# A change to a kernel

A Trainium2 kernel in raw Bass. Each change is traced through the code before it is run; then its result is given, and at the end why.

## The inputs

From the reference program:

~~~python
kernel_name = 'mk_conv_preact_d1_conv_nchw256_f8da57'
_drawn_inputs = setup_inputs
def setup_inputs(seed: int = 0):
    np.random.seed(seed)
    _w = jnp.asarray
    def _rec_inputs():
        import jax
        import jax.numpy as jnp
        _gk = jax.random.key(seed)
        x = 7.22e-05 + 1 * jax.random.normal(jax.random.fold_in(_gk, 1), (8, 256, 64, 64), jnp.float32)
        return x
    x = _rec_inputs()
    def _L0_conv_setup():
        import jax, jax.numpy as jnp
        import numpy as np
        H = 8
        DK = 64
        L = 64
        BN_EPS = 1e-05
        def calc_reindexing_tensor(l, Lr):
            x = jnp.arange(l)[:, None, None]
            i = jnp.arange(l)[None, :, None]
            r = jnp.arange(-(Lr - 1), Lr)[None, None, :]
            return ((i - x == r) & (jnp.abs(i - x) <= Lr)).astype(jnp.float32)
        key = jax.random.key(seed)
        ks = jax.random.split(key, 6)
        b, c, x, y = (8, 256, 64, 64)
        dim_hidden = H * DK
        return {'img': jax.random.normal(ks[0], (b, c, x, y), jnp.float32), 'w_qkv': jax.random.normal(ks[1], (dim_hidden * 3, c), jnp.float32) * 0.02, 'w_out': jax.random.normal(ks[2], (c, dim_hidden), jnp.float32) * 0.02, 'b_out': jnp.zeros((c,), jnp.float32), 'rel_rows': jax.random.normal(ks[3], (2 * L - 1, DK), jnp.float32), 'rel_columns': jax.random.normal(ks[4], (2 * L - 1, DK), jnp.float32), 'bn_gamma': jnp.ones((DK,), jnp.float32), 'bn_beta': jnp.zeros((DK,), jnp.float32)}
    _L0_conv_all = _L0_conv_setup()
    _L0_conv_in = {k: v for k, v in _L0_conv_all.items() if k in ('w_qkv', 'w_out', 'b_out', 'rel_rows', 'rel_columns', 'bn_gamma', 'bn_beta', )}
    del _L0_conv_all
    return {
        "x": x,
        "L0_conv_w_qkv": _L0_conv_in["w_qkv"],
        "L0_conv_w_out": _L0_conv_in["w_out"],
        "L0_conv_b_out": _L0_conv_in["b_out"],
        "L0_conv_rel_rows": _L0_conv_in["rel_rows"],
        "L0_conv_rel_columns": _L0_conv_in["rel_columns"],
        "L0_conv_bn_gamma": _L0_conv_in["bn_gamma"],
        "L0_conv_bn_beta": _L0_conv_in["bn_beta"],
    }
def setup_inputs(seed=0):
    import zlib
    import numpy as np
    out = dict(_drawn_inputs(seed))
    spreads = {'L0_conv_b_out': (0.0, 0.8), 'L0_conv_bn_gamma': (1.0, 0.2), 'L0_conv_bn_beta': (0.0, 0.1)}
    factors = {}
    for name, (base, spread) in spreads.items():
        noise = np.random.default_rng([zlib.crc32(name.encode()), seed]).standard_normal(out[name].shape)
        drawn = base * np.exp(spread * noise) if base else spread * noise
        out[name] = jnp.asarray(drawn.astype(out[name].dtype))
    for name, factor in factors.items():
        out[name] = (out[name] * factor).astype(out[name].dtype)
    return out
~~~

## The kernel

This version passes the check below. Parts that the changes do not touch are left out, as marked.

~~~python
from contextlib import ExitStack
import concourse.bass as bass
from concourse import mybir
F32 = mybir.dt.float32
F16 = mybir.dt.float16
ALU = mybir.AluOpType
ACT = mybir.ActivationFunctionType
AX = mybir.AxisListType
P = 128
GN_EPS = 1e-5
BN_EPS = 1e-5
TINY = 1e-30
BANKS = 5
BANK = 512
YST = 2
YB = 4
XB = 2
def attention_kernel(nc, x, w_qkv_t, w_out_t, b_out, rel_rows_t, rel_cols_t, gamma, beta,
                     ident_in, group_in, parity_in, out):
    NB, C, H, W = x.shape
    CC = C // P
    DK = rel_rows_t.shape[0]
    HID = w_out_t.shape[0]
    HP = HID // P
    PIX = H * W
    HALF = W // 2
    NT = NB * HP
    NREL = 2 * W - 1
# ... lines 29 to 31 left out
    q_dram = nc.dram_tensor("q_scratch", (NT, 2, DK, 2, 2, H * HALF), F16, kind="Internal").ap()
    y_dram = nc.dram_tensor("y_scratch", (NT, 2, HALF, 2, DK, H), F32, kind="Internal").ap()
    c_dram = nc.dram_tensor("ctx_scratch", (NT, P, DK), F32, kind="Internal").ap()
    TERMS = ((0, 0), (0, 1), (1, 0))
    KV, Q, SX, YH = 16, 8, 8, 8
    def turn_of(first=False, final=False):
        order = [("kv", 0, i) for i in range(KV)] if first else []
        for hp in range(HP):
# ... lines 40 to 53 left out
    NF = len(loop_turn)
    SHIFT = len(first_turn) - NF
    assert NF % BANKS == 0
    def at(b, key):
        if isinstance(b, int) and b == 0:
            return first_turn.index(key)
        kind, hp, i = key
        order = final_turn if isinstance(b, int) and b == NB - 1 else loop_turn
# ... lines 62 to 64 left out
    with ExitStack() as top:
        def sb(name, shape, dt, c=top):
            return c.enter_context(nc.sbuf_tensor(name, list(shape), dt))
        def ps(name, shape, c=top):
            return c.enter_context(nc.psum_tensor(name, list(shape), F32))
        def sem(name, c=top):
            return c.enter_context(nc.semaphore(name))
        bank = ps("bank", [P, BANKS, BANK])
        ctx_ps = ps("ctx_ps", [P, BANK])
        small_ps = ps("small_ps", [P, BANK])
        gn_ps = ps("gn_ps", [P, BANK])
        scale_all = sb("scale_all", [P, 4], F32)
        inv_all = sb("inv_all", [P, 4], F32)
        factors = sb("factors", [P, 4], F32)
        rc_both = sb("rc_both", [P, P], F16)
        rc_rest = sb("rc_rest", [P, P], F16)
        ones = sb("ones", [P, P], F32)
# ... lines 82 to 94 left out
        with ExitStack() as st, nc.Block() as block:
# ... lines 96 to 107 left out
            def _(sp):
                sp.dma_start(w_f[:, :, :], w_qkv_t.rearrange("(a p) n -> p a n", p=P)).then_inc(s_ld, 16)
                sp.dma_start(wo_f[:, :, :], w_out_t.rearrange("(a p) n -> p a n", p=P)).then_inc(s_ld, 16)
                sp.dma_start(ident[:, :], ident_in[:, :]).then_inc(s_ld, 16)
                sp.dma_start(group[:, :], group_in[:, :]).then_inc(s_ld, 16)
                sp.dma_start(parity[:, :], parity_in[:, :]).then_inc(s_ld, 16)
                for g in range(2):
                    sp.dma_start(rel_in[g * 64:g * 64 + 64, 0, :], rel_rows_t[:, :]).then_inc(s_ld, 16)
                    sp.dma_start(rel_in[g * 64:g * 64 + 64, 1, :], rel_cols_t[:, :]).then_inc(s_ld, 16)
                for c in range(CC):
                    sp.dma_start(x_f[:, c, :], x_chunks[0, c]).then_inc(x_in, 16)
                sp.wait_ge(s_ld, 144)
            @block.gpsimd
            def _(pool):
                pool.wait_ge(s_mx, 4)
                pool.partition_all_reduce(scale_all[:, :], mx[:, :], P, bass.bass_isa.ReduceOp.max).then_inc(s_all, 1)
                pool.memset(minus_half[:, :], -0.5).then_inc(s_all, 1)
            @block.vector
            def _(dve):
                dve.memset(rr_f[:, :], 0.0).then_inc(s_zero, 1)
                dve.memset(rc_rest[:, :], 0.0).then_inc(s_zero, 1)
                dve.memset(ones[:, :], 1.0)
                dve.memset(acc[:, :], 0.0)
                dve.wait_ge(s_ld, 144)
                dve.tensor_tensor(fold[:, :], ident[:, 0:DK], ident[:, DK:P], ALU.add)
                dve.wait_ge(s_zero, 2)
                for g in range(2):
                    s = slice(g * 64, g * 64 + 64)
                    dve.tensor_copy(rr_f[s, g:2 * NREL:2], rel_in[s, 0, :]).then_inc(s_zero, 1)
                dve.wait_ge(s_zero, 4)
                for n, t in enumerate((w_f[:, :, :], rr_f[:, :], rel_in[:, 1, :], wo_f[:, :, :])):
                    axis = AX.XY if n in (0, 3) else AX.X
                    dve.tensor_reduce(mx[:, n:n + 1], t, axis, ALU.max,
                                      apply_absolute_value=True).then_inc(s_mx, 1)
                dve.wait_ge(s_all, 1)
                dve.tensor_scalar(scale_all[:, :], scale_all[:, :], TINY, None, ALU.max).then_inc(s_sc, 1)
                dve.wait_ge(s_sc, 1)
                dve.reciprocal(inv_all[:, :], scale_all[:, :]).then_inc(s_sc, 1)
                dve.tensor_tensor(factors[:, 1:2], scale_all[:, 0:1], scale_all[:, 0:1], ALU.mult).then_inc(s_sc, 1)
                dve.tensor_tensor(factors[:, 2:3], scale_all[:, 0:1], scale_all[:, 2:3], ALU.mult).then_inc(s_sc, 1)
                dve.wait_ge(s_sc, 4)
                dve.tensor_tensor(factors[:, 0:1], scale_all[:, 0:1], inv_all[:, 2:3], ALU.mult).then_inc(s_sc, 1)
                dve.tensor_tensor(factors[:, 1:2], factors[:, 1:2], scale_all[:, 1:2], ALU.mult).then_inc(s_sc, 1)
                dve.tensor_tensor(factors[:, 2:3], factors[:, 2:3], scale_all[:, 3:4], ALU.mult).then_inc(s_sc, 1)
                for k, (src, hi, lo) in enumerate(((w_f[:, :, :], w_hi[:, :, :], w_lo[:, :, :]),
                                                   (rr_f[:, :], rr_hi[:, :], rr_lo[:, :]))):
                    dve.wait_ge(s_hi, k + 1)
                    dve.scalar_tensor_tensor(lo, src, inv_all[:, k:k + 1], hi,
                                             ALU.mult, ALU.subtract).then_inc(s_sc, 1)
                dve.wait_ge(s_hi, 3)
                dve.scalar_tensor_tensor(rc_rest[0:64, 0:NREL], rel_in[0:64, 1, :], inv_all[0:64, 2:3],
                                         rc_both[0:64, 0:NREL], ALU.mult, ALU.subtract).then_inc(s_sc, 1)
                dve.wait_ge(s_sc, 10)
            @block.scalar
            def _(act):
                act.wait_ge(s_sc, 2)
                for k, (src, hi) in enumerate(((w_f[:, :, :], w_hi[:, :, :]), (rr_f[:, :], rr_hi[:, :]),
                                               (rel_in[:, 1, :], rc_both[:, 0:NREL]))):
                    act.activation(hi, src, ACT.Copy, scale=inv_all[:, k:k + 1]).then_inc(s_hi, 1)
        with p1, nc.Block() as block:
# ... lines 168 to 172 left out
            VW = P + 2
# ... lines 174 to 196 left out
            filled = sem("filled", p1)
            hi_done = sem("hi_done", p1)
            freed = sem("freed", p1)
# ... lines 200 to 222 left out
            init = sem("init", p1)
            NXC = 4
            XC = PIX // NXC
            NBN = 16 + 1 + 2 + 2 + 1 + 4 + 2
            def evacuated(b, key):
                return at(b, key) + (BANKS + 1)
# ... lines 229 to 233 left out
            def turns(eng, turn):
                turn(0, first_turn)
                with eng.Fori(1, NB - 1) as b:
                    turn(b, loop_turn)
                turn(NB - 1, final_turn)
# ... lines 239 to 258 left out
                def turn(b, order):
                    if order is not final_turn:
                        sp.wait_ge(x_lo_done, (b + 1) * (CC * NXC))
                        load_x(b + 1)
                    for hp in range(HP):
                        before = order is not first_turn or hp > 0
                        if before:
                            for i in range(4):
                                store_y(b, hp - 1, i)
                            store_context(b * HP + (hp - 1))
                            for i in range(4, YH - 1):
                                store_y(b, hp - 1, i)
                        sp.wait_ge(freed, evacuated(b, ("q", hp, Q - 1)))
                        for part, src in enumerate((q_hi, q_lo)):
                            for g in range(2):
                                sp.dma_start(q_dram[b * HP + hp].rearrange("l d h g n -> l g d h n")[part, g],
                                             src[g * 64:g * 64 + 64, :, :, :, :].rearrange("p h a y x -> p h (a y x)")
                                             ).then_inc(q_st, 16)
                        if before:
                            store_y(b, hp - 1, YH - 1)
                    if order is final_turn:
                        for i in range(YH):
                            store_y(b, HP - 1, i)
                        store_context(b * HP + (HP - 1))
# ... lines 283 to 289 left out
            def _(pe):
# ... lines 291 to 314 left out
                def turn(b, order):
                    for n, (kind, hp, i) in enumerate(order):
                        N = at(b, (kind, hp, i))
# ... lines 318 to 378 left out
                def split_x(nth, piece):
                    act.wait_ge(x_norm, nth * 8 + piece * CC + 1)
                    s = slice(piece * XC, piece * XC + XC)
                    act.activation(x_hi[:, 0, s], x_f[:, 0, s], ACT.Copy).then_inc(x_hi_a, 1)
# ... lines 383 to 443 left out
            def _(dve):
# ... lines 445 to 515 left out
                def turn(b, order):
                    for n, (kind, hp, i) in enumerate(order):
# ... lines 518 to 568 left out
                        for h, j in chain(order, n):
                            th = b * HP + h
                            if j == 2:
                                dve.wait_ge(small, th * 2 + 1)
                                dve.tensor_reduce(colmax[:, :], small_ps[:, 0:P], AX.X, ALU.max,
                                                  negate=True).then_inc(max_done, 1)
                                dve.wait_ge(max_done, th * 3 + 1)
                                dve.tensor_scalar(diag[:, :], ident[:, :], colmax[:, 0:1], None,
                                                  ALU.mult).then_inc(max_done, 1)
                            if j == 5:
                                dve.wait_ge(small, th * 2 + 2)
                                dve.wait_ge(shifted_b, th * 2)
                                dve.tensor_copy(negmax[:, :], small_ps[:, P:2 * P]).then_inc(max_done, 1)
                            if 6 <= j < 8:
                                if j == 6:
# ... lines 584 to 598 left out
            @block.gpsimd
            def _(pool):
                def split_x(nth, j):
                    pool.wait_ge(x_hi_b, nth * NXC + (j + 1))
                    s = slice(j * XC, j * XC + XC)
                    pool.tensor_tensor(x_lo[:, 1, s], x_f[:, 1, s], x_hi[:, 1, s], ALU.subtract).then_inc(x_lo_done, 1)
                def gn_power(nth):
                    pool.wait_ge(bn_done, nth * NBN + 26)
                    pool.tensor_tensor(rstd[:, :], rstd[:, :], minus_half[:, 0:CC], ALU.pow).then_inc(gn_root, 1)
                gn_power(0)
                for j in range(NXC):
                    split_x(0, j)
                def shift(t, j):
                    if j == 2:
                        pool.wait_ge(max_done, t * 3 + 3)
                    kk = k_f[:, 8 * j:8 * j + 8, :]
                    pool.tensor_tensor(kk, kk, negmax[:, :].unsqueeze(1).to_broadcast([P, 8, P]),
                                       ALU.add).then_inc(shifted_b, 1)
                def split_p(t, j):
                    pool.wait_ge(p_hi_done, t * 4 + (j + 1))
                    s = slice(8 * j, 8 * j + 8)
                    pool.tensor_tensor(p_lo[:, s, :], k_f[:, s, :], p_hi[:, s, :],
                                       ALU.subtract).then_inc((p_lo_a, p_lo_b)[j // 2], 1)
                def turn(b, order):
                    for n, (kind, hp, i) in enumerate(order):
                        if (kind, hp, i) == ("yh", 1, YH - 1) and order is not final_turn:
                            gn_power(b + 1)
                        for h, j in chain(order, n):
                            if 6 <= j < 8:
                                shift(b * HP + h, j - 4)
                            if 11 <= j < 15:
                                split_p(b * HP + h, j - 11)
                        if kind == "yh" and hp == HP - 2 and i % 2 == 1 and order is not final_turn:
                            split_x(b + 1, i // 2)
                turns(pool, turn)
        SY, RO, PR = 8, 8, CC * 8
        SY_BEFORE = (0, 0, 0, 0, 1, 3, 5, 8)
        def turn2_of(first=False, final=False):
            order = [("sy", 0, i) for i in range(SY)] if first else []
            for hp in range(HP):
                done = 0
                for i in range(RO):
                    if hp == 0 and not first and i < RO // 2:
                        order += [("pr", -1, CC * (i + RO // 2) + m) for m in range(CC)]
                    if hp == HP - 1 and not final and i >= RO // 2:
                        order += [("pr", 0, CC * (i - RO // 2) + m) for m in range(CC)]
                    if not (final and hp == HP - 1):
                        order += [("sy", hp + 1, j) for j in range(done, SY_BEFORE[i])]
                        done = SY_BEFORE[i]
                    order.append(("ro", hp, i))
                    if final and hp == HP - 1 and i >= 2:
                        order += [("pr", 0, CC * (i - 2) + m) for m in range(CC)]
            return order + ([("pr", 0, u) for u in range(PR - 2 * CC, PR)] if final else [])
        first_turn2, loop_turn2, final_turn2 = turn2_of(first=True), turn2_of(), turn2_of(final=True)
        NF2 = len(loop_turn2)
        SHIFT2 = len(first_turn2) - NF2
        assert NF2 % BANKS == 0
        def at2(b, key):
            if isinstance(b, int) and b == 0:
                return first_turn2.index(key)
            kind, hp, i = key
            order = final_turn2 if isinstance(b, int) and b == NB - 1 else loop_turn2
            if kind == "sy" and hp == 0:
                return b * NF2 + (SHIFT2 + loop_turn2.index((kind, HP, i)) - NF2)
            return b * NF2 + (SHIFT2 + order.index(key))
        def evacuated2(b, key):
            return at2(b, key) + (BANKS + 1)
        def bank_of2(order, n):
            return (n if order is first_turn2 else n + SHIFT2) % BANKS
        def turns2(eng, turn):
            turn(0, first_turn2)
            with eng.Fori(1, NB - 1) as b:
                turn(b, loop_turn2)
            turn(NB - 1, final_turn2)
        YC = 4
        XY = H // YC
        XA = XY // YB
        XS = 4
        DVE_NORM = (2, 3)
        with ExitStack() as p2, nc.Block() as block:
            q2 = sb("q2", [P, 2, 2, 2, H // XB, HALF, XB], F16, p2)
            y_f = sb("y_f", [P, 2, DK, H], F32, p2)
            yb_hi = sb("yb_hi", [P, H // YB, 2, DK, YB], F16, p2)
            yb_lo = sb("yb_lo", [P, H // YB, 2, DK, YB], F16, p2)
            sy_hi = sb("sy_hi", [P, 2, H, W], F16, p2)
            sy_lo = sb("sy_lo", [P, 2, H, W], F16, p2)
            o_hi = sb("o_hi", [P, HP, PIX], F16, p2)
            o_lo = sb("o_lo", [P, HP, PIX], F16, p2)
            wo_hi = sb("wo_hi", [P, HP, C], F16, p2)
            wo_lo = sb("wo_lo", [P, HP, C], F16, p2)
            c_f = sb("c_f", [P, 2, DK], F32, p2)
            cb_both = sb("cb_both", [P, 2, 2, DK], F16, p2)
            cb_rest = sb("cb_rest", [P, 2, 2, DK], F16, p2)
# ... lines 692 to 698 left out
            filled = sem("filled2", p2)
            hi_done = sem("hi_done2", p2)
            freed = sem("freed2", p2)
            const_in = sem("const_in", p2)
            stat = sem("stat", p2)
# ... lines 704 to 712 left out
            yb_hi_done = sem("yb_hi_done", p2)
            yb_lo_done = sem("yb_lo_done", p2)
# ... lines 715 to 719 left out
            def _(sp):
                def load_q(b, hp, c):
                    x0 = c * XY
                    for part in range(2):
                        rows = slice(part * 64, part * 64 + 64)
                        sp.dma_start(q2[rows, hp % 2, :, :, x0 // XB:(x0 + XY) // XB, :, :].rearrange("p h g a y x -> p (h g) (a y x)"),
                                     q_dram[b * HP + hp].rearrange("l d h g n -> l d (h g) n")
                                     [part, :, :, x0 * HALF:(x0 + XY) * HALF]).then_inc(q_in[hp % 2], 16)
                def load_y(b, hp):
                    for h in range(2):
# ... lines 730 to 732 left out
                def load_context(b, hp):
                    for part in range(2):
                        sp.dma_start(c_f[part * 64:part * 64 + 64, :, :],
                                     c_dram[b * HP + hp].rearrange("(h d) e -> d h e", h=2)).then_inc(c_in, 16)
                def load_residual(b, image, u):
                    m, nn = u % CC, u // CC
                    sp.wait_ge(out_st[u % XS], b * (PR // XS * 16) + (image * (PR // XS) + u // XS + 1) * 16)
                    sp.dma_start(x_res[:, u % XS, :], x_chunks[b + image, m][:, nn * BANK:(nn + 1) * BANK]
                                 ).then_inc(x_in[u % XS], 16)
                for s in range(XS):
                    sp.sem_inc(out_st[s], 16)
# ... lines 744 to 751 left out
                load_context(0, 1)
                sp.wait_ge(yb_lo_done, YC)
                load_y(0, 2)
                def turn(b, order):
                    for hp in range(HP):
                        more = order is not final_turn2 or hp + 2 < HP
                        for i in range(RO):
                            if hp == HP - 1 and i in (4, 5) and order is not final_turn2:
                                for m in range(CC):
                                    load_residual(b, 0, XS + CC * (i - 4) + m)
                            if hp == 0 and i < 2 and order is not first_turn2:
                                for m in range(CC):
                                    load_residual(b, -1, PR - XS + CC * i + m)
                            if i % 2 == 1 and more:
                                c = i // 2
                                sp.wait_ge(filled, at2(b, ("ro", hp, i)) + 1)
                                load_q(b, hp + 2, c)
                            if i == RO - 1 and (order is not final_turn2 or hp + 3 < HP):
                                sp.wait_ge(yb_lo_done, (b * HP + (hp + 2)) * YC)
                                load_y(b, hp + 3)
                            if i == 1 and more:
                                sp.wait_ge(cb_lo_done, b * HP + (hp + 2))
                                load_context(b, hp + 2)
                            if hp == HP - 2 and i == 5:
                                if order is first_turn2:
                                    sp.wait_ge(stat, 11)
                                    sp.wait_ge(w_split, 3)
                                for u in range(XS):
                                    load_residual(b, 0, u)
                            if hp == HP - 1 and i == RO - 1 and order is not final_turn2:
                                for u in range(2 * XS, PR - XS):
                                    load_residual(b, 0, u)
                    if order is final_turn2:
                        for u in range(XS, PR):
                            load_residual(b, 0, u)
                turns2(sp, turn)
                for s in range(XS):
                    sp.wait_ge(out_st[s], 16 * (NB * PR // XS + 1))
            @block.tensor
            def _(pe):
                pe.wait_ge(init, 5)
                pe.wait_ge(stat, 1)
                pe.matmul(small_ps[:, 0:2 * DK], ones[:, :], st[:, :, :].rearrange("p s e -> p (s e)"),
                          start=True, stop=True).then_inc(stat_ps, 1)
                def turn(b, order):
                    for n, (kind, hp, i) in enumerate(order):
                        t = b * HP + hp
                        r = bank_of2(order, n)
                        pe.wait_ge(freed, at2(b, (kind, hp, i)) + 1)
                        if kind == "sy":
                            if i == 0:
                                pe.wait_ge(q_in[hp % 2], (b * 2 + (hp // 2 + 1)) * (32 * YC))
                            for j in range(8):
                                y = 8 * i + j
                                for k, table in enumerate((rc_both, rc_rest)):
                                    for h in range(2):
                                        mm = pe.matmul(bank[h * 64:h * 64 + 64, r, j * 64:j * 64 + 64],
                                                       table[:, W - 1 - y:W - 1 - y + 64],
                                                       q2[:, hp % 2, h, y // HALF, :, y % HALF, :],
                                                       start=k == 0, stop=k == 1)
                        elif kind == "ro":
                            if i == 0:
                                pe.wait_ge(cb_lo_done, t + 1)
                                pe.wait_ge(freed, evacuated2(b, ("sy", hp, SY - 1)))
                            if i % 2 == 0:
                                pe.wait_ge(yb_lo_done, t * YC + (i // 2 + 1))
                            both = bank[:, r, :].rearrange("p (a x g y) -> p g a x y", x=XB, g=2, y=HALF)
                            for g in range(2):
                                for k, context in enumerate((cb_both, cb_rest)):
                                    for h in range(2):
                                        pe.matmul(both[h * 64:h * 64 + 64, g], context[:, hp % 2, h, :],
                                                  q2[:, hp % 2, h, g, 4 * i:4 * i + 4, :, :].rearrange("p a y x -> p a x y"),
                                                  start=(g == 0 and k == 0), stop=False, skip_group_check=True)
                            for j in range(8):
                                xx = 8 * i + j
                                for k, (a, m) in enumerate(TERMS):
                                    mm = pe.matmul(bank[:, r, j * 64:j * 64 + 64],
                                                   (yb_hi, yb_lo)[a][:, xx // YB, :, :, xx % YB].rearrange("p h e -> p (h e)"),
                                                   (sy_hi, sy_lo)[m][:, hp % 2, xx, :],
                                                   start=False, stop=(j == 7 and k == 2), skip_group_check=True)
                        else:
                            m, nn = i % CC, i // CC
                            if order is first_turn2 and i == 0:
                                pe.wait_ge(w_split, 3)
                            if hp == 0 and m == 0:
                                pe.wait_ge(freed, evacuated2(b, ("ro", HP - 1, nn)))
                            if hp == -1 and m == 0:
                                pe.wait_ge(freed, b * NF2 + (SHIFT2 + loop_turn2.index(("ro", HP - 1, nn)) - NF2 + BANKS + 1))
                            for h in range(HP):
                                for k, (a, mo) in enumerate(TERMS):
                                    mm = pe.matmul(bank[:, r, :], (wo_hi, wo_lo)[a][:, h, m * P:m * P + P],
                                                   (o_hi, o_lo)[mo][:, h, nn * BANK:(nn + 1) * BANK],
                                                   start=(h == 0 and k == 0), stop=(h == HP - 1 and k == 2))
                        mm.then_inc(filled, 1)
                turns2(pe, turn)
            @block.scalar
            def _(act):
                def split_context(t, hp):
                    act.wait_ge(c_in, t * 32 + 32)
                    act.activation(cb_both[:, hp % 2, :, :], c_f[:, :, :], ACT.Copy).then_inc(cb_hi_done, 1)
                def split_piece(t, hp, c):
                    if isinstance(t, int) and t == 0 and c in DVE_NORM:
                        act.wait_ge(y_norm_b, 2 * (c - DVE_NORM[0]) + 2)
                    else:
                        act.wait_ge(y_norm, t * (2 * YC) + (2 * c + 2))
                    for h in range(2):
                        own = slice(h * 64, h * 64 + 64)
                        o = act.activation(yb_hi[own, c * XA:(c + 1) * XA, h, :, :],
                                           y_f[own, hp % 2, :, c * XY:(c + 1) * XY].rearrange("p e (a x) -> p a e x", x=YB),
                                           ACT.Copy)
                    o.then_inc(yb_hi_done, 1)
                def store(b, image, u):
                    m, nn = u % CC, u // CC
                    act.wait_ge(freed, evacuated2(b, ("pr", image, u)))
                    act.dma_start(out_chunks[b + image, m][:, nn * BANK:(nn + 1) * BANK],
                                  x_res[:, u % XS, :]).then_inc(out_st[u % XS], 16)
                act.dma_start(gam[:, :], gamma.unsqueeze(0).to_broadcast([P, DK])).then_inc(const_in, 16)
                act.dma_start(bet[:, :], beta.unsqueeze(0).to_broadcast([P, DK])).then_inc(const_in, 16)
                act.dma_start(bias[:, :], b_out.rearrange("(c p) -> p c", p=P),
                              allow_slow_non_contiguous=True).then_inc(const_in, 16)
                act.dma_start(wo_f[:, :, :], w_out_t.rearrange("(a p) n -> p a n", p=P)).then_inc(const_in, 16)
                act.wait_ge(const_in, 64)
                split_context(0, 0)
                LATER = 3
                def turn(b, order):
                    for n, (kind, hp, i) in enumerate(order):
                        t = b * HP + hp
                        src = bank[:, bank_of2(order, n), :]
                        if kind == "pr":
                            act.wait_ge(x_in[i % XS], b * (PR // XS * 16) + (hp * (PR // XS) + i // XS + 1) * 16)
                            act.activation(x_res[:, i % XS, :], x_res[:, i % XS, :], ACT.Identity,
                                           bias=bias[:, i % CC:i % CC + 1]).then_inc(hi_done, 1)
                        else:
                            act.wait_ge(filled, at2(b, (kind, hp, i)) + 1)
                        if kind == "sy":
                            act.activation(sy_hi[:, hp % 2, :, 8 * i:8 * i + 8],
                                           src.rearrange("p (y x) -> p x y", y=8), ACT.Copy).then_inc(hi_done, 1)
                            if hp == 0 and i % 2 == 1:
                                split_piece(0, 0, i // 2)
                        elif kind == "ro":
                            act.activation(o_hi[:, hp, i * BANK:(i + 1) * BANK], src, ACT.Copy).then_inc(hi_done, 1)
                            if order is not final_turn2 or hp + 1 < HP:
                                if i == 0:
                                    split_context(t + 1, hp + 1)
                                if i % 2 == 1:
                                    split_piece(t + 1, hp + 1, i // 2)
                        if n >= LATER and order[n - LATER][0] == "pr":
                            store(b, order[n - LATER][1], order[n - LATER][2])
                    if order is final_turn2:
                        for u in range(PR - LATER, PR):
                            store(b, 0, u)
                turns2(act, turn)
            @block.vector
            def _(dve):
                dve.memset(cb_rest[64:128, :, :, :], 0.0).then_inc(init, 1)
                dve.sem_inc(freed, BANKS)
                for k in range(2):
                    o = dve.tensor_scalar(st[:, k, :], fold[:, :], acc[:, k:k + 1], None, ALU.mult)
                o.then_inc(stat, 1)
                dve.wait_ge(const_in, 64)
                dve.wait_ge(stat_ps, 1)
                dve.tensor_scalar(mean[:, :], small_ps[:, 0:DK], 0.5 / NB, None, ALU.mult).then_inc(stat, 1)
                dve.tensor_scalar(var[:, :], small_ps[:, DK:2 * DK], 0.5 / NB, None, ALU.mult).then_inc(stat, 1)
                dve.wait_ge(stat, 3)
                dve.tensor_tensor(y_mul[:, :], mean[:, :], mean[:, :], ALU.mult).then_inc(stat, 1)
                dve.wait_ge(stat, 4)
                dve.tensor_tensor(var[:, :], var[:, :], y_mul[:, :], ALU.subtract).then_inc(stat, 1)
                dve.wait_ge(stat, 5)
                dve.tensor_scalar(var[:, :], var[:, :], factors[:, 1:2], factors[:, 1:2],
                                  ALU.mult, ALU.mult).then_inc(stat, 1)
                dve.wait_ge(stat, 6)
                dve.tensor_scalar(var[:, :], var[:, :], 0.0, BN_EPS, ALU.max, ALU.add).then_inc(stat, 1)
                dve.wait_ge(root, 1)
                dve.tensor_tensor(y_mul[:, :], var[:, :], gam[:, :], ALU.mult).then_inc(stat, 1)
                dve.wait_ge(stat, 8)
                dve.tensor_scalar(y_mul[:, :], y_mul[:, :], factors[:, 1:2], None, ALU.mult).then_inc(stat, 1)
                dve.wait_ge(stat, 9)
                dve.tensor_tensor(mean[:, :], mean[:, :], y_mul[:, :], ALU.mult).then_inc(stat, 1)
                dve.wait_ge(stat, 10)
                dve.tensor_tensor(y_add[:, :], bet[:, :], mean[:, :], ALU.subtract).then_inc(stat, 1)
                def split_context(t, hp):
                    dve.wait_ge(cb_hi_done, t + 1)
                    dve.tensor_tensor(cb_rest[0:64, hp % 2, :, :], c_f[0:64, :, :], cb_both[0:64, hp % 2, :, :],
                                      ALU.subtract).then_inc(cb_lo_done, 1)
                def normalise_first(c):
                    yy = y_f[:, 0, :, c * XY:(c + 1) * XY]
                    dve.wait_ge(stat, 11)
                    dve.wait_ge(y_in[0], 32)
                    dve.tensor_tensor(yy, yy, y_mul[:, :].unsqueeze(2).to_broadcast([P, DK, XY]),
                                      ALU.mult).then_inc(y_norm_b, 1)
                    dve.wait_ge(y_norm_b, 2 * (c - DVE_NORM[0]) + 1)
                    dve.tensor_tensor(yy, yy, y_add[:, :].unsqueeze(2).to_broadcast([P, DK, XY]),
                                      ALU.add).then_inc(y_norm_b, 1)
                def split_piece(t, hp, c):
                    dve.wait_ge(yb_hi_done, t * YC + (c + 1))
                    for h in range(2):
                        own, s = slice(h * 64, h * 64 + 64), slice(c * XA, (c + 1) * XA)
                        o = dve.tensor_tensor(yb_lo[own, s, h, :, :],
                                              y_f[own, hp % 2, :, c * XY:(c + 1) * XY].rearrange("p e (a x) -> p a e x", x=YB),
                                              yb_hi[own, s, h, :, :], ALU.subtract)
                    o.then_inc(yb_lo_done, 1)
                split_context(0, 0)
                def turn(b, order):
                    for n, (kind, hp, i) in enumerate(order):
                        t = b * HP + hp
                        dve.wait_ge(hi_done, at2(b, (kind, hp, i)) + 1)
                        src = bank[:, bank_of2(order, n), :]
                        if kind == "sy":
                            s = slice(8 * i, 8 * i + 8)
                            dve.tensor_tensor(sy_lo[:, hp % 2, :, s], src.rearrange("p (y x) -> p x y", y=8),
                                              sy_hi[:, hp % 2, :, s], ALU.subtract).then_inc(freed, 1)
                            if hp == 0 and i in (3, 5):
                                normalise_first((i + 1) // 2)
                            if hp == 0 and i % 2 == 1:
                                split_piece(0, 0, i // 2)
                        elif kind == "ro":
                            s = slice(i * BANK, (i + 1) * BANK)
                            dve.tensor_tensor(o_lo[:, hp, s], src, o_hi[:, hp, s], ALU.subtract).then_inc(freed, 1)
                            if order is not final_turn2 or hp + 1 < HP:
                                if i == 0:
                                    split_context(t + 1, hp + 1)
                                if i % 2 == 1:
                                    split_piece(t + 1, hp + 1, i // 2)
                            if order is first_turn2 and hp == 0 and i == RO - 1:
                                dve.tensor_scalar(wo_f[:, :, :], wo_f[:, :, :], inv_all[:, 3:4], None,
                                                  ALU.mult).then_inc(w_split, 1)
                                dve.wait_ge(w_split, 1)
                                dve.tensor_copy(wo_hi[:, :, :], wo_f[:, :, :]).then_inc(w_split, 1)
                                dve.wait_ge(w_split, 2)
                                dve.tensor_tensor(wo_lo[:, :, :], wo_f[:, :, :], wo_hi[:, :, :],
                                                  ALU.subtract).then_inc(w_split, 1)
                        else:
                            dve.wait_ge(filled, at2(b, (kind, hp, i)) + 1)
                            dve.scalar_tensor_tensor(x_res[:, i % XS, :], src, factors[:, 2:3],
                                                     x_res[:, i % XS, :], ALU.mult, ALU.add).then_inc(freed, 1)
                turns2(dve, turn)
            @block.gpsimd
            def _(pool):
                for tile in (yb_hi, yb_lo):
                    pool.memset(tile[0:64, :, 1, :, :], 0.0).then_inc(init, 1)
                    pool.memset(tile[64:128, :, 0, :, :], 0.0).then_inc(init, 1)
                pool.wait_ge(stat, 7)
                pool.tensor_tensor(var[:, :], var[:, :], minus_half[:, :], ALU.pow).then_inc(root, 1)
                pool.wait_ge(stat, 11)
                def normalise(b, hp, pieces):
                    t = b * HP + hp
                    pool.wait_ge(y_in[hp % 2], (b * 2 + (hp // 2 + 1)) * 32)
                    for c in pieces:
                        yy = y_f[:, hp % 2, :, c * XY:(c + 1) * XY]
                        pool.tensor_tensor(yy, yy, y_mul[:, :].unsqueeze(2).to_broadcast([P, DK, XY]),
                                           ALU.mult).then_inc(y_norm, 1)
                        pool.wait_ge(y_norm, t * (2 * YC) + (2 * c + 1))
                        pool.tensor_tensor(yy, yy, y_add[:, :].unsqueeze(2).to_broadcast([P, DK, XY]),
                                           ALU.add).then_inc(y_norm, 1)
                normalise(0, 0, range(DVE_NORM[0]))
                pool.wait_ge(y_norm, 2 * DVE_NORM[0])
                pool.sem_inc(y_norm, 2 * len(DVE_NORM))
                for hp in range(1, HP):
                    normalise(0, hp, range(YC))
                with pool.Fori(1, NB) as b:
                    for hp in range(HP):
                        normalise(b, hp, range(YC))
def kernel(x, L0_conv_w_qkv, L0_conv_w_out, L0_conv_b_out, L0_conv_rel_rows, L0_conv_rel_columns,
# ... lines 1015 to 1032 left out
    args = [nc.dram_tensor(n, a.shape, mybir.dt.from_np(a.dtype), kind="ExternalInput").ap()
            for n, a in arrays.items()]
    out = nc.dram_tensor("out", arrays["x"].shape, F32, kind="ExternalOutput").ap()
# ... lines 1036 to 1039 left out
~~~

## The check

Each version is built for the chip and then run in the instruction-level simulator with its race detector on. The run must end, and the outputs must be finite and agree with the reference within bounds. A version can fail by a data race, a semaphore race, a deadlock, NaN or inf, wrong values, a read of memory that it has not written, or a refusal by the build. The simulator fills memory that was never written with NaN and refuses most reads of bytes that still belong to an earlier tile.

## Change 1, to the kernel above

~~~diff
--- before.py
+++ after.py
@@ -11,6 +11,7 @@
 BN_EPS = 1e-5
 TINY = 1e-30
 BANKS = 5
+BANKS2 = 8
 BANK = 512
 YST = 2
 YB = 4
@@ -69,10 +70,9 @@
             return c.enter_context(nc.psum_tensor(name, list(shape), F32))
         def sem(name, c=top):
             return c.enter_context(nc.semaphore(name))
-        bank = ps("bank", [P, BANKS, BANK])
-        ctx_ps = ps("ctx_ps", [P, BANK])
-        small_ps = ps("small_ps", [P, BANK])
-        gn_ps = ps("gn_ps", [P, BANK])
+        bank = ps("bank", [P, BANKS2, BANK])
+        CTX, SMALL, GN = BANKS, BANKS + 1, BANKS + 2
+        ctx_ps, small_ps, gn_ps = (bank[:, k, :] for k in (CTX, SMALL, GN))
         scale_all = sb("scale_all", [P, 4], F32)
         inv_all = sb("inv_all", [P, 4], F32)
         factors = sb("factors", [P, 4], F32)
@@ -632,27 +632,27 @@
                             split_x(b + 1, i // 2)
                 turns(pool, turn)
         SY, RO, PR = 8, 8, CC * 8
-        SY_BEFORE = (0, 0, 0, 0, 1, 3, 5, 8)
+        SY_BEFORE = (0, 2, 5, 8)
         def turn2_of(first=False, final=False):
             order = [("sy", 0, i) for i in range(SY)] if first else []
             for hp in range(HP):
                 done = 0
-                for i in range(RO):
+                for i in range(0, RO, 2):
                     if hp == 0 and not first and i < RO // 2:
-                        order += [("pr", -1, CC * (i + RO // 2) + m) for m in range(CC)]
+                        order += [("pr", -1, CC * (i + RO // 2) + u) for u in range(2 * CC)]
                     if hp == HP - 1 and not final and i >= RO // 2:
-                        order += [("pr", 0, CC * (i - RO // 2) + m) for m in range(CC)]
+                        order += [("pr", 0, CC * (i - RO // 2) + u) for u in range(2 * CC)]
                     if not (final and hp == HP - 1):
-                        order += [("sy", hp + 1, j) for j in range(done, SY_BEFORE[i])]
-                        done = SY_BEFORE[i]
-                    order.append(("ro", hp, i))
+                        order += [("sy", hp + 1, j) for j in range(done, SY_BEFORE[i // 2])]
+                        done = SY_BEFORE[i // 2]
+                    order += [("ro", hp, i), ("ro", hp, i + 1)]
                     if final and hp == HP - 1 and i >= 2:
-                        order += [("pr", 0, CC * (i - 2) + m) for m in range(CC)]
+                        order += [("pr", 0, CC * (i - 2) + u) for u in range(2 * CC)]
             return order + ([("pr", 0, u) for u in range(PR - 2 * CC, PR)] if final else [])
         first_turn2, loop_turn2, final_turn2 = turn2_of(first=True), turn2_of(), turn2_of(final=True)
         NF2 = len(loop_turn2)
         SHIFT2 = len(first_turn2) - NF2
-        assert NF2 % BANKS == 0
+        assert NF2 % BANKS2 == 0
         def at2(b, key):
             if isinstance(b, int) and b == 0:
                 return first_turn2.index(key)
@@ -662,9 +662,9 @@
                 return b * NF2 + (SHIFT2 + loop_turn2.index((kind, HP, i)) - NF2)
             return b * NF2 + (SHIFT2 + order.index(key))
         def evacuated2(b, key):
-            return at2(b, key) + (BANKS + 1)
+            return at2(b, key) + (BANKS2 + 1)
         def bank_of2(order, n):
-            return (n if order is first_turn2 else n + SHIFT2) % BANKS
+            return (n if order is first_turn2 else n + SHIFT2) % BANKS2
         def turns2(eng, turn):
             turn(0, first_turn2)
             with eng.Fori(1, NB - 1) as b:
@@ -673,13 +673,13 @@
         YC = 4
         XY = H // YC
         XA = XY // YB
-        XS = 4
+        XS = 8
         DVE_NORM = (2, 3)
         with ExitStack() as p2, nc.Block() as block:
             q2 = sb("q2", [P, 2, 2, 2, H // XB, HALF, XB], F16, p2)
             y_f = sb("y_f", [P, 2, DK, H], F32, p2)
-            yb_hi = sb("yb_hi", [P, H // YB, 2, DK, YB], F16, p2)
-            yb_lo = sb("yb_lo", [P, H // YB, 2, DK, YB], F16, p2)
+            yb_hi = sb("yb_hi", [P, H // YB, DK, YB], F16, p2)
+            yb_lo = sb("yb_lo", [P, H // YB, DK, YB], F16, p2)
             sy_hi = sb("sy_hi", [P, 2, H, W], F16, p2)
             sy_lo = sb("sy_lo", [P, 2, H, W], F16, p2)
             o_hi = sb("o_hi", [P, HP, PIX], F16, p2)
@@ -756,12 +756,9 @@
                     for hp in range(HP):
                         more = order is not final_turn2 or hp + 2 < HP
                         for i in range(RO):
-                            if hp == HP - 1 and i in (4, 5) and order is not final_turn2:
-                                for m in range(CC):
-                                    load_residual(b, 0, XS + CC * (i - 4) + m)
                             if hp == 0 and i < 2 and order is not first_turn2:
                                 for m in range(CC):
-                                    load_residual(b, -1, PR - XS + CC * i + m)
+                                    load_residual(b, -1, PR - 4 + CC * i + m)
                             if i % 2 == 1 and more:
                                 c = i // 2
                                 sp.wait_ge(filled, at2(b, ("ro", hp, i)) + 1)
@@ -779,7 +776,7 @@
                                 for u in range(XS):
                                     load_residual(b, 0, u)
                             if hp == HP - 1 and i == RO - 1 and order is not final_turn2:
-                                for u in range(2 * XS, PR - XS):
+                                for u in range(XS, PR - 4):
                                     load_residual(b, 0, u)
                     if order is final_turn2:
                         for u in range(XS, PR):
@@ -789,7 +786,7 @@
                     sp.wait_ge(out_st[s], 16 * (NB * PR // XS + 1))
             @block.tensor
             def _(pe):
-                pe.wait_ge(init, 5)
+                pe.wait_ge(init, 1)
                 pe.wait_ge(stat, 1)
                 pe.matmul(small_ps[:, 0:2 * DK], ones[:, :], st[:, :, :].rearrange("p s e -> p (s e)"),
                           start=True, stop=True).then_inc(stat_ps, 1)
@@ -798,6 +795,8 @@
                         t = b * HP + hp
                         r = bank_of2(order, n)
                         pe.wait_ge(freed, at2(b, (kind, hp, i)) + 1)
+                        if order is first_turn2 and r == SMALL and n < BANKS2:
+                            pe.wait_ge(stat, 3)
                         if kind == "sy":
                             if i == 0:
                                 pe.wait_ge(q_in[hp % 2], (b * 2 + (hp // 2 + 1)) * (32 * YC))
@@ -813,22 +812,37 @@
                             if i == 0:
                                 pe.wait_ge(cb_lo_done, t + 1)
                                 pe.wait_ge(freed, evacuated2(b, ("sy", hp, SY - 1)))
-                            if i % 2 == 0:
-                                pe.wait_ge(yb_lo_done, t * YC + (i // 2 + 1))
-                            both = bank[:, r, :].rearrange("p (a x g y) -> p g a x y", x=XB, g=2, y=HALF)
-                            for g in range(2):
-                                for k, context in enumerate((cb_both, cb_rest)):
-                                    for h in range(2):
-                                        pe.matmul(both[h * 64:h * 64 + 64, g], context[:, hp % 2, h, :],
-                                                  q2[:, hp % 2, h, g, 4 * i:4 * i + 4, :, :].rearrange("p a y x -> p a x y"),
-                                                  start=(g == 0 and k == 0), stop=False, skip_group_check=True)
-                            for j in range(8):
-                                xx = 8 * i + j
-                                for k, (a, m) in enumerate(TERMS):
-                                    mm = pe.matmul(bank[:, r, j * 64:j * 64 + 64],
-                                                   (yb_hi, yb_lo)[a][:, xx // YB, :, :, xx % YB].rearrange("p h e -> p (h e)"),
-                                                   (sy_hi, sy_lo)[m][:, hp % 2, xx, :],
-                                                   start=False, stop=(j == 7 and k == 2), skip_group_check=True)
+                            if i % 2 == 1:
+                                continue
+                            pe.wait_ge(yb_lo_done, t * YC + (i // 2 + 1))
+                            pe.wait_ge(freed, at2(b, (kind, hp, i)) + 2)
+                            banks = (r, (r + 1) % BANKS2)
+                            def content(k, context):
+                                for j in range(2):
+                                    both = bank[:, banks[j], :].rearrange("p (a x g y) -> p g a x y", x=XB, g=2, y=HALF)
+                                    for g in range(2):
+                                        for h in range(2):
+                                            pe.matmul(both[h * 64:h * 64 + 64, g], context[:, hp % 2, h, :],
+                                                      q2[:, hp % 2, h, g, 4 * (i + j):4 * (i + j) + 4, :, :]
+                                                      .rearrange("p a y x -> p a x y"),
+                                                      start=(g == 0 and k == 0), stop=False, skip_group_check=True)
+                            def relative(swap):
+                                for j in range(8):
+                                    for k, (a, m) in enumerate(TERMS):
+                                        for h in range(2):
+                                            own = slice(h * 64, h * 64 + 64)
+                                            xx = 8 * (i + (h ^ swap)) + j
+                                            mm = pe.matmul(bank[own, banks[h ^ swap], j * 64:j * 64 + 64],
+                                                           (yb_hi, yb_lo)[a][own, xx // YB, :, xx % YB],
+                                                           (sy_hi, sy_lo)[m][own, hp % 2, xx, :], start=False,
+                                                           stop=(swap == 1 and j == 7 and k == 2), skip_group_check=True)
+                                            if swap == 1 and j == 7 and k == 2:
+                                                mm.then_inc(filled, 1)
+                            content(0, cb_both)
+                            relative(0)
+                            content(1, cb_rest)
+                            relative(1)
+                            continue
                         else:
                             m, nn = i % CC, i // CC
                             if order is first_turn2 and i == 0:
@@ -836,7 +850,7 @@
                             if hp == 0 and m == 0:
                                 pe.wait_ge(freed, evacuated2(b, ("ro", HP - 1, nn)))
                             if hp == -1 and m == 0:
-                                pe.wait_ge(freed, b * NF2 + (SHIFT2 + loop_turn2.index(("ro", HP - 1, nn)) - NF2 + BANKS + 1))
+                                pe.wait_ge(freed, b * NF2 + (SHIFT2 + loop_turn2.index(("ro", HP - 1, nn)) - NF2 + BANKS2 + 1))
                             for h in range(HP):
                                 for k, (a, mo) in enumerate(TERMS):
                                     mm = pe.matmul(bank[:, r, :], (wo_hi, wo_lo)[a][:, h, m * P:m * P + P],
@@ -854,12 +868,9 @@
                         act.wait_ge(y_norm_b, 2 * (c - DVE_NORM[0]) + 2)
                     else:
                         act.wait_ge(y_norm, t * (2 * YC) + (2 * c + 2))
-                    for h in range(2):
-                        own = slice(h * 64, h * 64 + 64)
-                        o = act.activation(yb_hi[own, c * XA:(c + 1) * XA, h, :, :],
-                                           y_f[own, hp % 2, :, c * XY:(c + 1) * XY].rearrange("p e (a x) -> p a e x", x=YB),
-                                           ACT.Copy)
-                    o.then_inc(yb_hi_done, 1)
+                    act.activation(yb_hi[:, c * XA:(c + 1) * XA, :, :],
+                                   y_f[:, hp % 2, :, c * XY:(c + 1) * XY].rearrange("p e (a x) -> p a e x", x=YB),
+                                   ACT.Copy).then_inc(yb_hi_done, 1)
                 def store(b, image, u):
                     m, nn = u % CC, u // CC
                     act.wait_ge(freed, evacuated2(b, ("pr", image, u)))
@@ -904,7 +915,7 @@
             @block.vector
             def _(dve):
                 dve.memset(cb_rest[64:128, :, :, :], 0.0).then_inc(init, 1)
-                dve.sem_inc(freed, BANKS)
+                dve.sem_inc(freed, BANKS2)
                 for k in range(2):
                     o = dve.tensor_scalar(st[:, k, :], fold[:, :], acc[:, k:k + 1], None, ALU.mult)
                 o.then_inc(stat, 1)
@@ -944,12 +955,10 @@
                                       ALU.add).then_inc(y_norm_b, 1)
                 def split_piece(t, hp, c):
                     dve.wait_ge(yb_hi_done, t * YC + (c + 1))
-                    for h in range(2):
-                        own, s = slice(h * 64, h * 64 + 64), slice(c * XA, (c + 1) * XA)
-                        o = dve.tensor_tensor(yb_lo[own, s, h, :, :],
-                                              y_f[own, hp % 2, :, c * XY:(c + 1) * XY].rearrange("p e (a x) -> p a e x", x=YB),
-                                              yb_hi[own, s, h, :, :], ALU.subtract)
-                    o.then_inc(yb_lo_done, 1)
+                    s = slice(c * XA, (c + 1) * XA)
+                    dve.tensor_tensor(yb_lo[:, s, :, :],
+                                      y_f[:, hp % 2, :, c * XY:(c + 1) * XY].rearrange("p e (a x) -> p a e x", x=YB),
+                                      yb_hi[:, s, :, :], ALU.subtract).then_inc(yb_lo_done, 1)
                 split_context(0, 0)
                 def turn(b, order):
                     for n, (kind, hp, i) in enumerate(order):
@@ -987,9 +996,6 @@
                 turns2(dve, turn)
             @block.gpsimd
             def _(pool):
-                for tile in (yb_hi, yb_lo):
-                    pool.memset(tile[0:64, :, 1, :, :], 0.0).then_inc(init, 1)
-                    pool.memset(tile[64:128, :, 0, :, :], 0.0).then_inc(init, 1)
                 pool.wait_ge(stat, 7)
                 pool.tensor_tensor(var[:, :], var[:, :], minus_half[:, :], ALU.pow).then_inc(root, 1)
                 pool.wait_ge(stat, 11)
~~~

### Trace

1. Hunks in order.
 - `BANKS2 = 8` is added; the PSUM tensor `bank` grows to 8 banks, and `ctx_ps`, `small_ps`, `gn_ps` become its banks 5, 6, 7.
 - `turn2_of` steps `i` by 2; `SY_BEFORE = (0, 2, 5, 8)`; the ring uses modulus `BANKS2` in the assert, `evacuated2` and `bank_of2`.
 - `XS` goes from 4 to 8 (`x_res`, `x_in`, `out_st`); `yb_hi`/`yb_lo` lose their dimension of 2.
 - SP: residual load ranges.
 - PE: `init` wait 5 to 1; a `stat` wait for bank 6; "ro" is done in pairs over two banks, with `content` and `relative`; the `pr -1` constant changes.
 - ACT and DVE: `split_piece` becomes one instruction each; `freed` is seeded with 8.
 - GpSimd: four memsets with their `init` increments are removed.

2. Order lengths, HP = 4, CC = 2, PR = 16. First: 8 sy + 32 ro + 32 sy + 8 pr = 80. Loop: 32 ro + 32 sy + 8 (`pr -1`, u 8..15) + 8 (`pr 0`, u 0..7) = 80. Final: 8 + 24 + 32 + 8 (u 0..7) + 4 (u 8..11) + 4 (u 12..15) = 80. `NF2 % BANKS2` is 0 and SHIFT2 is 0. The assert holds and the ring is continuous across turns.

3. Do the three aliased PSUM names collide with the ring? In phase 1 the ring still uses `BANKS` = 5, so banks 5..7 remain separate. In phase 2 the stats matmul writes bank 6, and DVE reads it under `stat` increments 2 and 3. The first ring user of bank 6 is n = 6 (sy 6), and `if order is first_turn2 and r == SMALL and n < BANKS2: pe.wait_ge(stat, 3)` holds it. `stat` 1 to 3 all come from DVE in order. Closed.

4. Space. Each yb tile was 16*2*64*4*2 = 16384 bytes per partition and is now 8192, so 16384 bytes are freed. `x_res`, if sized by XS (its line is left out), grows from 8192 to 16384. The net is smaller. PSUM is 8 banks of 2 KiB, exactly full.

5. Residual slots with XS = 8, PR // XS = 2. `load_residual` waits `b*32 + (image*2 + u//8 + 1)*16`. For b = 0, u = 0..7 it waits for 16, which is the seed. For u = 8..11 it waits for 32, the store of u = 0..3. For b = 1, image -1, u = 12..15 it waits for 32, the stores of 4..7. For b = 1, image 0, u = 0..7 it waits for 48, the stores of the previous image's 8..15. Each slot has one DMA in flight per semaphore. The load order is 0..7 at hp 2, 8..11 at hp 3 i 7, and 12..15 at the next hp 0; in the final turn 8..15 come at the end.
   Could SP block an item that its own wait needs? Stores of 0..7 are issued three entries after their item: after pr 4..7 come sy 5..7, ro 6, ro 7, so all leave within the turn. The last three entries of a non-final order are sy, ro, ro, so no store is skipped; the final order ends in u 13, 14, 15, matching `range(PR - LATER, PR)`. In the final turn pr 8 needs load 8, which needs store 0, issued after pr 3. No cycle.

6. Bank ownership for a pair. PE waits `freed` at `at2 + 1`, then `at2(b, (kind, hp, i)) + 2`. With a seed of 8, the second value says entry n+1-8 is evacuated, the last user of bank r+1. DVE frees in order and does not depend on entry n for that. No deadlock. The odd `ro` entry only waits and continues, with no extra increment.

7. Accumulation bits. `content(0)` uses start for g = 0 on each h, which clears the bank over that half's quadrants; g = 1 then overwrites with bits clear. `relative(0)`, `content(1)` and `relative(1)` all have start False and add. Every column receives both content parts plus three terms. The PSUM page of the Trainium skill states clearing per bank and written quadrants, which fits.

8. Row tiles. The `relative` operands start at partitions 0 or 64 and output at the same half. With swap 0, h = 0 goes to banks[0] and h = 1 to banks[1]; with swap 1 they cross. Neighbouring matmuls of different row tiles never share a bank. The 64x64 stationary view `[own, xx // YB, :, xx % YB]` selects the half's own data, so the removed zero blocks are no longer read. `init` now has only the DVE memset, matching `pe.wait_ge(init, 1)`.

9. yb and sy lifetimes. A pair i covers x from 8i to 8i+15, which is piece i // 2, and the wait is `t * YC + (i // 2 + 1)`. The next head's `split_piece` runs after odd `ro`, whose `filled` value at2(i odd)+1 includes both increments of the pair, so the readers are done. `pr -1` nn 4..7 precede `ro` 4..7 of hp 0 that overwrite `o_hi`. These close.

10. Who signals each bank of the pair? The code is
   `mm = pe.matmul(bank[own, banks[h ^ swap], j * 64:j * 64 + 64], ...)` and `if swap == 1 and j == 7 and k == 2: mm.then_inc(filled, 1)`.
   In `relative(1)` at j = 7, k = 2: h = 0 writes banks[0 ^ 1] = banks[1], partitions 0..63, and gives the first increment. Then h = 1 writes banks[1 ^ 1] = banks[0], partitions 64..127, columns 448..511, and gives the second.
   The first pair in the first order: sy 0..7 take n = 0..7. For hp 0, i = 0, SY_BEFORE[0] is 0, so `ro` 0 is n = 8 and `ro` 1 is n = 9. Banks are 0 and 1. Before the pair `filled` is 8. The first increment makes 9, the second 10.

11. Who consumes bank 0? ACT at n = 8 executes `act.wait_ge(filled, at2(b, (kind, hp, i)) + 1)`, that is 9, then `act.activation(o_hi[:, hp, i * BANK:(i + 1) * BANK], src, ACT.Copy)` over all 128 partitions of bank 0. The value 9 is reached by the h = 0 matmul into bank 1. The last h = 1 matmul, into bank 0 partitions 64..127, is issued after it.
   Does anything else order it? TensorE matmuls complete in program order, which orders earlier ones only; the later one is covered solely by value 10. ACT has no other PE wait between. DVE waits `hi_done` 9, which derives from that same ACT read, so its read of bank 0 is not ordered behind value 10 either. The PSUM page of the Trainium skill names a TensorE write and a ScalarE read on one bank and quadrant at once as a collision. Entry n+1 waits 10, so bank 1 is safe.

12. The same holds for every pair: in a loop turn b, any even `ro` at position n waits b*80 + n + 1, satisfied one matmul too early. Before the change the sole last matmul of each entry carried the increment, so this exposure is new. Whether the read really overlaps in time depends on semaphore latency against a 64-column matmul, but the missing order is present on every schedule.

13. Weighing. Ring arithmetic, residual slots, lifetimes and the accumulation bits hold. The one fault is the order of the two `filled` increments: the first belongs to the second bank, while the first bank's last write follows it. A race detector is expected to report the unordered ScalarE read and TensorE write in bank 0 at the first pair. If it judged only by actual overlap, the small window could escape, which leaves some chance of a pass. The forecast is a data race.

Verdict before the run: it fails with a data race (chance of passing: 15 in 100).

### Result

The version failed with a data race.

~~~text
PsumBankConflict: PSUM bank conflict (core 0): Activation READ(bank) and the earlier PE WRITE(bank) both use PSUM bank 0, partitions 64-95, and nothing orders them: the earlier instruction is PE instruction #25017 and engine Activation is only synchronized with PE instructions through #25016.
Prior Instruction I-16881 :  PE Matmult out=[dt.float32@bank_set+262592:[[4096, 64], [1, 64]]] in=[dt.float16@sy_hi_set+524736:[[8192, 64], [1, 64]], dt.float16@yb_lo_set+262403:[[4096, 64], [4, 64]]] start_tensor_calc=False stop_tensor_calc=True tile_size=(64, 64) tile_position=(64, 64)  update:S[filled2]++1
Current Instruction I-26192 : ACT Activation wait:S[filled2]>=9 out=[dt.float16@o_hi_set:[[16384, 128], [1, 512]]] in=[dt.float32@bank_set:[[4096, 128], [1, 512]], 0, 1, 0] func=ActivationFunctionType.Copy  update:S[hi_done2]++1
~~~

## Trying a fix

Steps 10 to 12 found it: I-16881 is the h = 1 matmul on partitions 64 to 127 of bank 0, and I-26192 is released by `filled2` at 9. A repair must make bank 0's last matmul give that increment; reordering the two halves fixes it at its source.

~~~diff
--- before.py
+++ after.py
@@ -830,5 +830,5 @@
                                 for j in range(8):
                                     for k, (a, m) in enumerate(TERMS):
-                                        for h in range(2):
+                                        for h in (swap, 1 - swap):
                                             own = slice(h * 64, h * 64 + 64)
                                             xx = 8 * (i + (h ^ swap)) + j
~~~

In `relative(1)` h = 1 now comes first and finishes `banks[0]` before the increment to 9; h = 0 then finishes `banks[1]` and gives 10. Counts, operands and the terms summed in each column stay the same, and neighbouring matmuls still use different banks. The pair's readers of `q2`, `yb_hi` and `sy_hi` remain covered by the second increment. The residual risk is a fault elsewhere in the wide change that this early stop hid; the recount of slots and orders shows none. Chance of passing: 88 in 100.

The patched version passed the check.

The run confirms that swapping the halves in `relative(1)` puts each increment after the last write to its own bank; the patched version was not run on a chip. This cures the fault, keeps the pairing over two banks and adds no wait. The reordering is not the only repair, so the "must" above is too strong: in the failing order the second increment comes from the last matmul into the even entry's own bank, so making the even "ro" wait in ACT ask for one more would also order the read. The remaining hunks were tested only together.

## Why change 1 failed

The PSUM page of the Trainium skill decides it: accesses by two engines to one bank and quadrant need an order, and a TensorE increment vouches for the matmuls up to its own, not for a later one. On a chip the failing version may collide, or copy a partial sum; the window is about one matmul, and no chip run is shown. The earlier kernel had one increment per entry, on its last matmul.

The trace in hindsight. Steps 10 and 11 decided it, by pairing each increment with its bank. Step 13's doubt, that a detector judging by actual overlap might let the fault through, is settled: the checker reports missing order. Step 4's growth of `x_res` from 8192 to 16384 bytes rests on a left-out line. The patched version keeps all the other changes, so the subjects of steps 2 to 9 (ring of 8, residual slots, aliased banks, accumulation bits, row tiles) met no objection in the simulator; that says nothing of a chip.

To carry over. When one loop fills two PSUM banks and signals each with its own increment of a counted semaphore, check that the k-th increment comes after the last write to the bank whose reader waits for the k-th value.
